# A change to a kernel

A Trainium2 kernel in raw Bass. Each change is traced through the code before it is run; then its result is given, and at the end why.

## The inputs

From the reference program:

~~~python
kernel_name = 'mk_dlrm_tower_d1_rec_r8_0ae9fb'
~~~

The reference program's inputs, by name, type and shape:

~~~text
dense_ctx: float32 [1024, 16]
ids: int32 [1024, 39]
tbl_0: float32 [12500, 16]
tbl_1: float32 [12500, 16]
tbl_2: float32 [1000, 16]
tbl_3: float32 [1000, 16]
tbl_4: float32 [12500, 16]
tbl_5: float32 [1250, 16]
tbl_6: float32 [125000, 16]
tbl_7: float32 [1250, 16]
tbl_8: float32 [1250, 16]
tbl_9: float32 [12500, 16]
tbl_10: float32 [1250, 16]
tbl_11: float32 [125000, 16]
tbl_12: float32 [125000, 16]
tbl_13: float32 [1000, 16]
tbl_14: float32 [12500, 16]
tbl_15: float32 [1250, 16]
tbl_16: float32 [1000, 16]
tbl_17: float32 [12500, 16]
tbl_18: float32 [1000, 16]
tbl_19: float32 [1250, 16]
tbl_20: float32 [12500, 16]
tbl_21: float32 [125000, 16]
tbl_22: float32 [1000, 16]
tbl_23: float32 [1000, 16]
tbl_24: float32 [125000, 16]
tbl_25: float32 [1250, 16]
tbl_26: float32 [125000, 16]
tbl_27: float32 [125000, 16]
tbl_28: float32 [1000, 16]
tbl_29: float32 [12500, 16]
tbl_30: float32 [12500, 16]
tbl_31: float32 [12500, 16]
tbl_32: float32 [1000, 16]
tbl_33: float32 [125000, 16]
tbl_34: float32 [12500, 16]
tbl_35: float32 [1000, 16]
tbl_36: float32 [12500, 16]
tbl_37: float32 [12500, 16]
tbl_38: float32 [12500, 16]
W_top1: float32 [400, 512]
b_top1: float32 [512]
W_top2: float32 [512, 256]
b_top2: float32 [256]
W_top3: float32 [256, 1]
L0_rec_W0: float32 [128, 1521]
L0_rec_b0: float32 [128]
L0_rec_W1: float32 [128, 4992]
L0_rec_b1: float32 [128]
L0_rec_W2: float32 [128, 4992]
L0_rec_b2: float32 [128]
~~~

## The kernel

This version passes the check below. Parts that the changes do not touch are left out, as marked.

~~~python
import concourse.bass as bass
from concourse import mybir
from contextlib import ExitStack
FIELDS, D, H = 39, 16, 128
P = 128
TABLES = FIELDS
def build_tower(nc, dense_ctx, ids, tables, W_top1, b_top1, W_top2, b_top2, W_top3, W0, b0, W1, b1, W2, b2, out):
    f32, f32r, i32 = mybir.dt.float32, mybir.dt.float32r, mybir.dt.int32
    ALU = mybir.AluOpType
    ACT = mybir.ActivationFunctionType
    AX = mybir.AxisListType
    BATCH = ids.shape[0]
    CHUNKS = BATCH // P
    COLS = D * P
    HALF = COLS // 2
    SHIFTS = FIELDS // 2 + 1
    PER_TILE = P // FIELDS
    PAIR_TILES = -(-SHIFTS // PER_TILE)
    SHIFTS_OF = [min(PER_TILE, SHIFTS - PER_TILE * t) for t in range(PAIR_TILES)]
    ROWS_OF = [n * FIELDS for n in SHIFTS_OF]
    BANK = 512
    GROUP = BANK // H
    GROUPS = -(-FIELDS // GROUP)
    SLOTS = 4
    SLOT_COUNT = [16 * sum(SHIFTS_OF[s::SLOTS]) for s in range(SLOTS)]
    RING = 4
    SAMPLES_PER_G = P // D
    G_GROUPS = P // SAMPLES_PER_G
    GCOLS = FIELDS + 1
    M1, M2 = W_top1.shape[1], W_top2.shape[1]
    DENSE = dense_ctx.shape[1]
    ACT_GROUPS = (1, 3, 6, 9)
    WIDTH = [min(GROUP, FIELDS - GROUP * g) for g in range(GROUPS)]
    DVE_BEFORE = [sum(WIDTH[h] for h in range(g) if h not in ACT_GROUPS) for g in range(GROUPS + 1)]
    ACT_BEFORE = [sum(WIDTH[h] for h in range(g) if h in ACT_GROUPS) for g in range(GROUPS + 1)]
    DVE_UNITS, ACT_UNITS = DVE_BEFORE[GROUPS], ACT_BEFORE[GROUPS]
    TERMS = ACT_UNITS + 2
    assert TERMS == 17 and P % FIELDS == P - 3 * FIELDS
    XB_SLICE = 2
    L0_FIRST = 2
    G_FIRST = 3
    Z2_SLICES = {11: (0, 20), 12: (20, FIELDS)}
    H1_SLICE, H2_SLICE, Y_SLICE = 13, 14, 15
    MID = 3
    Y_GROUP = 7
    QUARTERS = 4
    ctx = ExitStack()
    with ctx:
        def sb(name, shape, dt=f32):
            return ctx.enter_context(nc.sbuf_tensor(name, shape, dt))
        def sem(name):
            return ctx.enter_context(nc.semaphore(name))
# ... lines 53 to 55 left out
        v_t = sb("v_t", [PER_TILE * FIELDS, PAIR_TILES, H])
        wtop1 = sb("wtop1", [P, 4, M1])
        wtop2 = sb("wtop2", [P, M1 // P, M2])
        wtop3 = sb("wtop3", [P, M2 // P])
# ... lines 60 to 66 left out
        ident = sb("ident", [P, P])
        own = sb("own", [P, SAMPLES_PER_G])
        dense_t = sb("dense_t", [DENSE, BATCH])
# ... lines 70 to 72 left out
        e_mid = sb("e_mid", [P, 2 * FIELDS, D])
        e_cur = sb("e_cur", [P, FIELDS, D])
        x0_t = sb("x0_t", [2 * FIELDS, COLS])
        x0_rep = sb("x0_rep", [PER_TILE * FIELDS, HALF])
        pairs = sb("pairs", [PER_TILE * FIELDS, SLOTS, HALF])
# ... lines 78 to 81 left out
        x2_r = sb("x2_r", [P, G_GROUPS, H])
        xb = [sb(f"xb{i}", [P, G_GROUPS, FIELDS]) for i in range(3)]
        blocks = sb("blocks", [P, 2, SAMPLES_PER_G, GCOLS])
        g_t = sb("g_t", [P, GCOLS, P])
        z0_part = sb("z0_part", [P, P])
        z0_new = sb("z0_new", [P, P])
        z0_old = sb("z0_old", [P, P])
        z2_sb = sb("z2_sb", [P, P])
        h1_sb = sb("h1_sb", [P, M1 // P, P])
        h2_sb = sb("h2_sb", [P, M2 // P, P])
# ... lines 92 to 96 left out
        ring = ctx.enter_context(nc.psum_tensor("ring", [P, RING, BANK], f32))
        l0_ps = ctx.enter_context(nc.psum_tensor("l0_ps", [P, HALF], f32))
        side = ctx.enter_context(nc.psum_tensor("side", [P, 2, BANK], f32))
        y_dram = out.rearrange("b o -> o b")
        x2_dram = nc.dram_tensor("x2_scratch", [D, P, H], f32, kind="Internal").ap()
# ... lines 102 to 106 left out
        idx_ready, gathered, e_cur_ready, e_mid_ready, xb_moved, xb_kept = (
            sem("idx_ready"), sem("gathered"), sem("e_cur_ready"), sem("e_mid_ready"), sem("xb_moved"),
            sem("xb_kept"))
        x0t_ps, x0t_ready, xb_ps, xb_ready = sem("x0t_ps"), sem("x0t_ready"), sem("xb_ps"), sem("xb_ready")
        rep_in = sem("rep_in")
        pair_in = [sem(f"pair_in{s}") for s in range(SLOTS)]
        pair_made, pair_used = sem("pair_made"), sem("pair_used")
        x1_hi_ready, x1_lo_ready, z0_summed, z0_ready, z0_kept = (
            sem("x1_hi_ready"), sem("x1_lo_ready"), sem("z0_summed"), sem("z0_ready"), sem("z0_kept"))
        y_group, act_group, dve_unit = sem("y_group"), sem("act_group"), sem("dve_unit")
        folded, x2_done = sem("folded"), sem("x2_done")
        x2_out, x2_in = sem("x2_out"), sem("x2_in")
        block_made, g_ps, g_ready = sem("block_made"), sem("g_ps"), sem("g_ready")
        z2_ps, z2_ready, h1_ps, h1_ready, h2_ps, h2_ready, y_ps, y_ready, y_out = (
            sem(n) for n in ("z2_ps", "z2_ready", "h1_ps", "h1_ready", "h2_ps", "h2_ready", "y_ps", "y_ready",
                             "y_out"))
        block = ctx.enter_context(nc.Block())
        def after(eng, semaphore, count):
            if not isinstance(count, int) or count > 0:
                eng.wait_ge(semaphore, count)
        def steps(eng, step):
            step(-1, first=True, layer1=False, following=True, previous=False, gathers=True)
            step(0, layer1=True, following=True, previous=False, gathers=True)
            with eng.Fori(1, CHUNKS - 2) as c:
                step(c, layer1=True, following=True, previous=True, gathers=True)
            step(CHUNKS - 2, layer1=True, following=True, previous=True, gathers=False)
            step(CHUNKS - 1, layer1=True, following=False, previous=True, gathers=False)
            step(CHUNKS, layer1=False, following=False, previous=True, gathers=False)
        SETUP_W1, SETUP_W2 = GROUPS, GROUPS
        SETUP_V = -(-PAIR_TILES // 4)
        SETUP_DENSE = CHUNKS // 4
        SETUP = SETUP_V + SETUP_DENSE + SETUP_W1 + SETUP_W2
        @block.sync
        def _(sp):
            sp.dma_start(ids_sb[:, :, :], ids.rearrange("(c p) f -> p c f", p=P)).then_inc(ids_in, 16)
            sp.dma_start(w0_raw, W0).then_inc(w0_in, 16)
# ... lines 143 to 146 left out
            sp.dma_start(b2_col[:, :], col(b2)).then_inc(small_in, 16)
            sp.dma_start(b1_rows[:, :], b1.rearrange("(o h) -> o h", o=1).to_broadcast([P, H])).then_inc(small_in, 16)
            sp.dma_start(wtop1[:, 0:3, :], W_top1[0:3 * P, :].rearrange("(t p) m -> p t m", p=P)).then_inc(top_in, 16)
            sp.dma_start(wtop1[0:DENSE, 3, :], W_top1[3 * P:, :]).then_inc(top_in, 16)
            sp.dma_start(wtop2[:, :, :], W_top2.rearrange("(t p) m -> p t m", p=P)).then_inc(top_in, 16)
            with nc.allow_non_contiguous_dma(reason="a few hundred words onto the partitions"):
                sp.dma_start(wtop3[:, :], W_top3.rearrange("(t p) o -> p (t o)", p=P)).then_inc(top_in, 16)
                sp.dma_start(btop1[:, :], b_top1.rearrange("(t p) -> p t", p=P)).then_inc(top_in, 16)
                sp.dma_start(btop2[:, :], b_top2.rearrange("(t p) -> p t", p=P)).then_inc(top_in, 16)
            sp.wait_ge(setup_ps, SETUP - SETUP_W2)
            sp.dma_start(w12_raw, W2).then_inc(w2_in, 16)
            def step(c, layer1, following, previous, gathers, first=False):
                def pair_tile(half, t):
                    before = t - SLOTS if t >= SLOTS else (t + SLOTS if t + SLOTS < PAIR_TILES else t) - PAIR_TILES
                    after(sp, pair_used, PAIR_TILES * (2 * (c + 1) + half) + before + 1)
                    for n in range(SHIFTS_OF[t]):
                        s = PER_TILE * t + n
                        sp.dma_start(pairs[n * FIELDS:(n + 1) * FIELDS, t % SLOTS, :],
                                     x0_t[s:s + FIELDS, half * HALF:(half + 1) * HALF]
                                     ).then_inc(pair_in[t % SLOTS], 16)
                def rep(half):
                    after(sp, x0t_ready, 4 * (c + 1) + 2 * half + 2)
                    after(sp, pair_made, PAIR_TILES * (2 * (c + 1) + half))
                    for n in range(PER_TILE):
                        sp.dma_start(x0_rep[n * FIELDS:(n + 1) * FIELDS, :],
                                     x0_t[0:FIELDS, half * HALF:(half + 1) * HALF]).then_inc(rep_in, 16)
                def x2_write(chunk, q):
                    n = D // QUARTERS
                    after(sp, x2_done, D * chunk + n * (q + 1))
                    after(sp, x2_in, 16 * chunk)
                    sp.dma_start(x2_dram[n * q:n * (q + 1), :, :].rearrange("d b h -> b d h"),
                                 x2_s[:, n * q:n * (q + 1), :]).then_inc(x2_out, 16)
                if previous:
                    x2_write(c - 1, QUARTERS - 1)
                    after(sp, x2_out, 16 * QUARTERS * c)
                    after(sp, g_ps, G_GROUPS * (c - 1))
                    sp.dma_start(x2_r[:, :, :],
                                 x2_dram.rearrange("d (b g) h -> (d b) g h", g=G_GROUPS)
                                 ).then_inc(x2_in, 16)
                for half in range(2):
                    if following:
                        rep(half)
                    for t in range(PAIR_TILES):
                        if following:
                            pair_tile(half, t)
                        if layer1 and t == PAIR_TILES // 2 and half == 1:
                            x2_write(c, 1)
                    if layer1:
                        x2_write(c, 2 * half)
                if previous:
                    after(sp, y_ready, c)
                    sp.dma_start(y_dram[:, bass.ds((c - 1) * P, P)], y_sb[0:1, :]).then_inc(y_out, 16)
            steps(sp, step)
            sp.wait_ge(y_out, 16 * CHUNKS)
            sp.wait_ge(x2_out, 16 * QUARTERS * CHUNKS)
        @block.gpsimd
        def _(pool):
            def gather(chunk, f):
                nc.gpsimd.indirect_dma_start(
                    e_in[:, f, :], None, tables[f], bass.IndirectOffsetOnAxis(ap=idx[:, f:f + 1], axis=0)
                ).then_inc(gathered, 16)
            pool.wait_ge(ids_in, 16)
            nc.gpsimd.tensor_copy(idx[:, :], ids_sb[:, 0, :]).then_inc(idx_ready, 1)
            nc.gpsimd.memset(ident[:, :], 0.0).then_inc(zeroed, 1)
            pool.wait_ge(zeroed, 1)
            nc.gpsimd.affine_select(out=ident[:, :], in_=ident[:, :], compare_op=ALU.not_equal, fill=1.0, base=0,
                                    pattern=[[-1, P]], channel_multiplier=1).then_inc(consts_made, 1)
            pool.wait_ge(idx_ready, 1)
            for f in range(FIELDS):
                gather(0, f)
            def step(c, layer1, following, previous, gathers, first=False):
                def next_index():
                    pool.wait_ge(gathered, 16 * FIELDS * (c + 2))
                    nc.gpsimd.tensor_copy(idx[:, :], ids_sb[:, c + 2, :]).then_inc(idx_ready, 1)
                if not layer1:
                    if gathers:
                        next_index()
                        pool.wait_ge(idx_ready, c + 3)
                        pool.wait_ge(e_mid_ready, c + 2)
                        for f in range(FIELDS):
                            gather(c + 2, f)
                    return
                for d in range(D):
                    t = terms[:, d % 2]
                    n = D * c + d
                    after(pool, act_group, len(ACT_GROUPS) * (n + 1))
                    after(pool, dve_unit, DVE_UNITS * (n + 1))
                    if d == 0:
                        after(pool, x2_out, 16 * QUARTERS * c)
                    for i, w in enumerate((8, 4, 2, 1)):
                        nc.gpsimd.tensor_tensor(t[:, 0:w, :], t[:, 0:w, :], t[:, w:2 * w, :],
                                                ALU.add).then_inc(folded, 1)
                        if i == 0 and d == 0 and gathers:
                            next_index()
                            pool.wait_ge(idx_ready, c + 3)
                            pool.wait_ge(e_mid_ready, c + 2)
                        pool.wait_ge(folded, 4 * n + i + 1)
                    nc.gpsimd.tensor_tensor(x2_s[:, d, :], t[:, 0, :], t[:, TERMS - 1, :],
                                            ALU.add).then_inc(x2_done, 1)
                    if gathers:
                        for f in range(3 * d, min(3 * d + 3, FIELDS)):
                            gather(c + 2, f)
            steps(pool, step)
        @block.scalar
        def _(act):
            def setup_copy(batch, dst, rows, width):
                act.wait_ge(setup_ps, batch + 1)
                nc.scalar.activation(dst, ring[0:rows, batch % RING, 0:width], ACT.Copy).then_inc(setup_hi, 1)
            batch = 0
            for q in range(SETUP_V):
# ... lines 257 to 266 left out
            for dst in (w1_hi, w2_t):
                for q in range(GROUPS):
                    n = min(BANK, FIELDS * H - BANK * q)
                    setup_copy(batch, dst[:, BANK * q:BANK * q + n], P, n)
                    batch += 1
            def step(c, layer1, following, previous, gathers, first=False):
                def x1_half(chunk, half):
                    after(act, pair_used, 14 * chunk + 7 * half + 7)
                    after(act, y_group, GROUPS * (D * (chunk - 1) + D // 2 * (half + 1)))
                    nc.scalar.activation(x1_hi[:, half * HALF:(half + 1) * HALF], l0_ps[:, :], ACT.Identity,
                                         bias=b0_col[:, 0:1]).then_inc(x1_hi_ready, 1)
                def side_work(d):
                    e = d - 1
                    if following and 0 <= e < 2:
                        for q in (2 * e, 2 * e + 1):
                            after(act, x0t_ps, 4 * (c + 1) + q + 1)
                            for s in range(SLOTS):
                                after(act, pair_in[s], SLOT_COUNT[s] * 2 * (c + 1))
                            after(act, rep_in, 16 * PER_TILE * 2 * (c + 1))
                            after(act, xb_ps, 2 * (c + 1))
                            nc.scalar.activation(x0_t[:, q * BANK:(q + 1) * BANK], side[0:2 * FIELDS, q % 2, :],
                                                 ACT.Copy).then_inc(x0t_ready, 1)
                    if following and e == XB_SLICE:
                        n = G_GROUPS // 2
                        for q in range(2):
                            after(act, xb_ps, 2 * (c + 1) + q + 1)
                            after(act, xb_kept, c + 1)
                            nc.scalar.activation(xb[0][:, n * q:n * (q + 1), :], side[:, q, 0:n * FIELDS],
                                                 ACT.Copy).then_inc(xb_ready, 1)
                    if following and e == L0_FIRST + PAIR_TILES - 1:
                        x1_half(c + 1, 0)
                    if previous and G_FIRST <= e < G_FIRST + G_GROUPS // 2:
                        for g in (2 * (e - G_FIRST), 2 * (e - G_FIRST) + 1):
                            n = G_GROUPS * (c - 1) + g
                            after(act, g_ps, n + 1)
                            after(act, h1_ps, c - 1)
                            nc.scalar.activation(
                                g_t[:, :, g::G_GROUPS],
                                side[:, g % 2, 0:SAMPLES_PER_G * GCOLS].rearrange("p (b j) -> p j b", j=GCOLS),
                                ACT.Copy).then_inc(g_ready, 1)
                    if previous and e == 12:
                        after(act, z2_ps, c)
                        after(act, h1_ps, c - 1)
                        nc.scalar.activation(z2_sb[:, :], side[:, 0, 0:P], ACT.Identity,
                                             bias=b2_sum[:, 0:1]).then_inc(z2_ready, 1)
                    if previous and e == H1_SLICE:
                        after(act, h1_ps, c)
                        after(act, h2_ps, c - 1)
                        for m in range(M1 // P):
                            last = nc.scalar.activation(h1_sb[:, m, :], side[:, 1, m * P:(m + 1) * P], ACT.Relu,
                                                        bias=btop1[:, m:m + 1])
                        last.then_inc(h1_ready, 1)
                    if previous and e == H2_SLICE:
                        after(act, h2_ps, c)
                        after(act, y_ps, c - 1)
                        for m in range(M2 // P):
                            last = nc.scalar.activation(h2_sb[:, m, :], side[:, 0, m * P:(m + 1) * P], ACT.Relu,
                                                        bias=btop2[:, m:m + 1])
                        last.then_inc(h2_ready, 1)
                if not first:
                    if layer1:
# ... lines 328 to 348 left out
                if previous:
# ... lines 350 to 352 left out
                    after(act, y_out, 16 * (c - 1))
                    nc.scalar.activation(y_sb[0:1, :], side[0:1, 1, 0:P], ACT.Copy).then_inc(y_ready, 1)
            act.wait_ge(small_in, 48)
            act.wait_ge(bias_sums, 2)
# ... lines 357 to 359 left out
        def _(dve):
            dve.wait_ge(w0_in, 16)
            nc.vector.tensor_copy(v_raw[:, 0:FIELDS], w0_raw[:, 0:FIELDS * FIELDS:FIELDS + 1])
            for s in range(1, SHIFTS):
# ... lines 364 to 373 left out
            last.then_inc(v_made, 1)
            dve.wait_ge(small_in, 48)
            nc.vector.tensor_scalar(b0_sum[:, :], b0_col[:, :], float(D), None, ALU.mult).then_inc(bias_sums, 1)
            nc.vector.tensor_scalar(b2_sum[:, :], b2_col[:, :], float(D), None, ALU.mult).then_inc(bias_sums, 1)
            dve.wait_ge(consts_made, 1)
            nc.vector.tensor_reduce(own[:, :], ident[:, :].rearrange("p (d b) -> p b d", d=D), AX.X,
                                    ALU.add).then_inc(own_made, 1)
            dve.wait_ge(own_made, 1)
            for i in range(2):
                nc.vector.tensor_copy(blocks[:, i, :, FIELDS], own[:, :])
            for q in range(GROUPS):
                batch = SETUP_V + SETUP_DENSE + q
                n = min(BANK, FIELDS * H - BANK * q)
                dve.wait_ge(setup_hi, batch + 1)
                nc.vector.tensor_tensor(w1_lo[:, BANK * q:BANK * q + n], ring[:, batch % RING, 0:n],
                                        w1_hi[:, BANK * q:BANK * q + n].bitcast(f32),
                                        ALU.subtract).then_inc(setup_lo, 1)
            def step(c, layer1, following, previous, gathers, first=False):
                def x1_half(chunk, half):
                    x = slice(half * HALF, (half + 1) * HALF)
                    after(dve, x1_hi_ready, 2 * chunk + half + 1)
                    nc.vector.scalar_tensor_tensor(out=x1_lo[:, x], in0=l0_ps[:, :], scalar=b0_col[:, 0:1],
                                                   in1=x1_hi[:, x].bitcast(f32), op0=ALU.add,
                                                   op1=ALU.subtract).then_inc(x1_lo_ready, 1)
                    dst = z0_part if half == 0 else z0_new
                    if half == 1 and not (isinstance(chunk, int) and chunk == 0):
                        after(dve, h1_ps, chunk - 1)
                        nc.vector.tensor_copy(z0_old[:, :], z0_new[:, :]).then_inc(z0_kept, 1)
                        dve.wait_ge(z0_kept, chunk)
                    nc.vector.tensor_reduce(dst[:, :], l0_ps[:, :].rearrange("p (d b) -> p b d", b=P),
                                            AX.X, ALU.add).then_inc(z0_summed, 1)
                    if half == 1:
                        after(dve, z0_summed, 2 * chunk + 2)
                        nc.vector.scalar_tensor_tensor(out=z0_new[:, :], in0=z0_part[:, :], scalar=b0_sum[:, 0:1],
                                                       in1=z0_new[:, :], op0=ALU.add,
                                                       op1=ALU.add).then_inc(z0_ready, 1)
                def side_work(d):
                    if following and d == 0:
                        after(dve, gathered, 16 * FIELDS * (c + 2))
                        after(dve, x0t_ps, 4 * (c + 1))
                        after(dve, e_cur_ready, c + 1)
                        for i in range(2):
                            last = nc.vector.tensor_copy(e_mid[:, i * FIELDS:(i + 1) * FIELDS, :], e_in[:, :, :])
                        last.then_inc(e_mid_ready, 1)
                    if d == 1 and not first and not (isinstance(c, int) and c < 0):
                        if previous:
                            after(dve, xb_kept, c)
                            nc.vector.tensor_copy(xb[2][:, :, :], xb[1][:, :, :]).then_inc(xb_moved, 1)
                        if layer1:
                            after(dve, xb_ready, 2 * (c + 1))
                            after(dve, xb_moved, c)
                            nc.vector.tensor_copy(xb[1][:, :, :], xb[0][:, :, :]).then_inc(xb_kept, 1)
                    if following and d >= L0_FIRST:
                        half, t = divmod(d - L0_FIRST, PAIR_TILES)
                        rows = ROWS_OF[t]
                        s = t % SLOTS
                        k = 2 * (c + 1) + half
                        after(dve, rep_in, 16 * PER_TILE * (k + 1))
                        after(dve, pair_in[s], SLOT_COUNT[s] * k + 16 * sum(SHIFTS_OF[s:t + 1:SLOTS]))
                        nc.vector.tensor_tensor(pairs[0:rows, s, :], x0_rep[0:rows, :], pairs[0:rows, s, :],
                                                ALU.mult).then_inc(pair_made, 1)
                    if following and d == L0_FIRST + PAIR_TILES:
                        x1_half(c + 1, 0)
                    if previous and G_FIRST <= d < G_FIRST + G_GROUPS // 2:
                        if d == G_FIRST:
                            after(dve, xb_moved, c)
                        for g in (2 * (d - G_FIRST), 2 * (d - G_FIRST) + 1):
                            n = G_GROUPS * (c - 1) + g
                            after(dve, g_ps, n - g if g < 2 else n - 1)
                            shape = [P, SAMPLES_PER_G, FIELDS]
                            nc.vector.tensor_tensor(
                                blocks[:, g % 2, :, 0:FIELDS],
                                xb[2][:, g:g + 1, :].to_broadcast(shape),
                                own[:, :].unsqueeze(2).to_broadcast(shape), ALU.mult).then_inc(block_made, 1)
                if layer1:
                    after(dve, act_group, len(ACT_GROUPS) * D * c)
                    after(dve, dve_unit, DVE_UNITS * D * c)
                    after(dve, e_mid_ready, c + 1)
                    nc.vector.tensor_copy(e_cur[:, :, :], e_mid[:, 0:FIELDS, :]).then_inc(e_cur_ready, 1)
                    x1_half(c, 1)
                    dve.wait_ge(e_cur_ready, c + 1)
                for d in range(D):
                    if not layer1:
                        side_work(d)
                        continue
                    n = D * c + d
                    after(dve, x2_done, n - 1)
                    unit = 0
                    for g in range(GROUPS):
                        if g == MID:
                            side_work(d)
                        if g in ACT_GROUPS:
                            continue
                        after(dve, y_group, GROUPS * n + g + 1)
                        for i in range(WIDTH[g]):
                            j = GROUP * g + i
                            y = ring[:, (GROUPS * d + g) % RING, i * H:(i + 1) * H]
# ... lines 471 to 475 left out
                            elif unit == 1:
                                nc.vector.tensor_scalar(acc, y, e_cur[:, j, d:d + 1], None,
                                                        ALU.mult).then_inc(dve_unit, 1)
                            else:
                                after(dve, dve_unit, DVE_UNITS * n + unit - 1)
# ... lines 481 to 486 left out
        def _(pe):
            pe.wait_ge(consts_made, 1)
            batch = 0
            def bank_free(batch):
                after(pe, setup_hi, batch - RING + 1)
                after(pe, setup_lo, min(batch - RING + 1 - SETUP_V - SETUP_DENSE, SETUP_W1))
# ... lines 493 to 514 left out
                    for i, j in enumerate(range(GROUP * q, min(GROUP * (q + 1), FIELDS))):
                        last = nc.tensor.transpose(ring[:, batch % RING, i * H:(i + 1) * H],
                                                   w12_raw[:, j * H:(j + 1) * H], ident[:, :])
                    last.then_inc(setup_ps, 1)
                    batch += 1
            def step(c, layer1, following, previous, gathers, first=False):
                def layer0(d):
                    half, t = divmod(d - L0_FIRST, PAIR_TILES)
                    rows = ROWS_OF[t]
                    n = 2 * (c + 1) + half
                    if t == 0:
                        after(pe, x1_hi_ready, n)
                        after(pe, x1_lo_ready, n)
                        after(pe, z0_summed, n)
                    after(pe, pair_made, PAIR_TILES * n + t + 1)
                    for x in range(0, HALF, BANK):
                        last = nc.tensor.matmul(l0_ps[:, x:x + BANK], v_t[0:rows, t, :], pairs[0:rows, t % SLOTS, x:x + BANK],
                                                start=(t == 0), stop=(t == PAIR_TILES - 1))
                    last.then_inc(pair_used, 1)
                def layer_y():
                    after(pe, h2_ready, c)
                    for k in range(M2 // P):
                        last = nc.tensor.matmul(side[0:1, 1, 0:P], wtop3[:, k:k + 1], h2_sb[:, k, :],
                                                start=(k == 0), stop=(k == M2 // P - 1))
                    last.then_inc(y_ps, 1)
                def end_of_slice(d):
                    if following and d < 2:
                        if d == 0:
                            after(pe, e_mid_ready, c + 2)
                            after(pe, h2_ready, c - 1)
                            after(pe, y_ready, c - 1)
                        for q in (2 * d, 2 * d + 1):
                            after(pe, x0t_ready, 4 * (c + 1) + q - 1)
                            for i in range(4):
                                last = nc.tensor.transpose(side[0:2 * FIELDS, q % 2, i * P:(i + 1) * P],
                                                           e_mid[:, :, 4 * q + i], ident[:, :])
                            last.then_inc(x0t_ps, 1)
                    if following and d == XB_SLICE:
                        n = G_GROUPS // 2
                        if not layer1:
                            after(pe, x0t_ready, 4 * (c + 1) + 4)
                        for q in range(2):
                            for i in range(n):
                                r = q * n + i
                                last = nc.tensor.transpose(side[:, q, i * FIELDS:(i + 1) * FIELDS],
                                                           x0_t[0:FIELDS, r::G_GROUPS],
                                                           ident[0:FIELDS, 0:FIELDS])
                            last.then_inc(xb_ps, 1)
                    if previous and G_FIRST <= d < G_FIRST + G_GROUPS // 2:
                        if d == G_FIRST:
                            after(pe, x2_in, 16 * c)
                            if not (isinstance(c, int) and c >= CHUNKS - 1):
                                after(pe, xb_ready, 2 * (c + 2))
                            after(pe, h2_ready, c - 1)
                            after(pe, y_ready, c - 1)
                        for g in (2 * (d - G_FIRST), 2 * (d - G_FIRST) + 1):
                            n = G_GROUPS * (c - 1) + g
                            after(pe, block_made, n + 1)
                            if g >= 2:
                                after(pe, g_ready, n - 1)
                            nc.tensor.matmul(side[:, g % 2, 0:SAMPLES_PER_G * GCOLS], x2_r[:, g, :],
                                             blocks[:, g % 2, :, :].rearrange("p b j -> p (b j)"),
                                             start=True, stop=True).then_inc(g_ps, 1)
                    if previous and d in Z2_SLICES:
                        j0, j1 = Z2_SLICES[d]
                        after(pe, g_ready, G_GROUPS * c)
                        for j in range(j0, j1):
                            last = nc.tensor.matmul(side[:, 0, 0:P], w2_t[:, j * H:(j + 1) * H], g_t[:, j, :],
                                                    start=(j == 0), stop=(j == FIELDS - 1))
                        if j1 == FIELDS:
                            last.then_inc(z2_ps, 1)
                    if previous and d == H1_SLICE:
                        after(pe, z2_ready, c)
                        after(pe, z0_ready, c)
                        if layer1:
                            after(pe, z0_kept, c)
                        z0 = z0_old if layer1 else z0_new
                        for m in range(M1 // P):
                            for k, z in enumerate((z0[:, :], g_t[:, FIELDS, :], z2_sb[:, :],
                                                   dense_t[:, bass.ds((c - 1) * P, P)])):
                                rows = DENSE if k == 3 else P
                                last = nc.tensor.matmul(side[:, 1, m * P:(m + 1) * P],
                                                        wtop1[0:rows, k, m * P:(m + 1) * P], z,
                                                        start=(k == 0), stop=(k == 3))
                        last.then_inc(h1_ps, 1)
                    if previous and d == H2_SLICE:
                        after(pe, h1_ready, c)
                        for m in range(M2 // P):
                            for k in range(M1 // P):
                                last = nc.tensor.matmul(side[:, 0, m * P:(m + 1) * P],
                                                        wtop2[:, k, m * P:(m + 1) * P], h1_sb[:, k, :],
                                                        start=(k == 0), stop=(k == M1 // P - 1))
                        last.then_inc(h2_ps, 1)
                    if previous and not layer1 and d == Y_SLICE:
                        layer_y()
                    if following and d >= L0_FIRST:
                        layer0(d)
                for d in range(D):
                    if layer1:
                        if d % (D // 2) == 0:
                            k = 2 * c + d // (D // 2) + 1
                            after(pe, x1_hi_ready, k)
                            after(pe, x1_lo_ready, k)
                        x = slice(d * P, (d + 1) * P)
                        for g in range(GROUPS):
                            if previous and d == Y_SLICE and g == Y_GROUP:
                                layer_y()
                            width = WIDTH[g] * H
                            w = slice(g * BANK, g * BANK + width)
                            if following and d == XB_SLICE and g == GROUPS - 1:
                                after(pe, x0t_ready, 4 * (c + 1) + 4)
                            slice_before, b = (D * c + d, g - RING) if g >= RING else (D * c + d - 1, g - RING + GROUPS)
                            if b in ACT_GROUPS:
                                after(pe, act_group, len(ACT_GROUPS) * slice_before
                                      + sum(h <= b for h in ACT_GROUPS))
                            else:
                                after(pe, dve_unit, DVE_UNITS * slice_before + DVE_BEFORE[b + 1])
                            acc = ring[:, (GROUPS * d + g) % RING, 0:width]
                            nc.tensor.matmul(acc, x1_hi[:, x], w1_hi[:, w], start=True, stop=False)
                            nc.tensor.matmul(acc, x1_hi[:, x], w1_lo[:, w], start=False, stop=False)
                            nc.tensor.matmul(acc, x1_lo[:, x], w1_hi[:, w], start=False,
                                             stop=True).then_inc(y_group, 1)
                    end_of_slice(d)
            pe.wait_ge(top_in, 96)
            pe.wait_ge(setup_hi, SETUP)
            pe.wait_ge(setup_lo, SETUP_W1)
            steps(pe, step)
_TABLES = [f"tbl_{f}" for f in range(TABLES)]
_INS = (["dense_ctx", "ids"] + _TABLES + ["W_top1", "b_top1", "W_top2", "b_top2", "W_top3"]
        + [f"L0_rec_{kind}{layer}" for layer in range(3) for kind in "Wb"])
def kernel(**inputs):
# ... lines 646 to 651 left out
    for name in _INS:
        a = _np.ascontiguousarray(inputs[name])
        arrays[f"in_{name}"] = a
        aps[name] = nc.dram_tensor(f"in_{name}", a.shape, _mybir.dt.from_np(a.dtype), kind="ExternalInput").ap()
    batch = arrays["in_ids"].shape[0]
    out = nc.dram_tensor("out_y", (batch, 1), _mybir.dt.float32, kind="ExternalOutput").ap()
# ... lines 658 to 662 left out
~~~

## The check

Each version is built for the chip and then run in the instruction-level simulator with its race detector on. The run must end, and the outputs must be finite and agree with the reference within bounds. A version can fail by a data race, a semaphore race, a deadlock, NaN or inf, wrong values, a read of memory that it has not written, or a refusal by the build. The simulator fills memory that was never written with NaN and refuses most reads of bytes that still belong to an earlier tile.

## Change 1, to the kernel above

~~~diff
--- before.py
+++ after.py
@@ -36,13 +36,16 @@
     DVE_UNITS, ACT_UNITS = DVE_BEFORE[GROUPS], ACT_BEFORE[GROUPS]
     TERMS = ACT_UNITS + 2
     assert TERMS == 17 and P % FIELDS == P - 3 * FIELDS
+    TWO_AT = (4, 8)
     XB_SLICE = 2
-    L0_FIRST = 2
+    L0_FIRST, L0_AT = 2, (2, 6)
     G_FIRST = 3
-    Z2_SLICES = {11: (0, 20), 12: (20, FIELDS)}
-    H1_SLICE, H2_SLICE, Y_SLICE = 13, 14, 15
+    Z2_SLICES, Z2_AT_ONCE = (11, 12), 2
+    H1_SLICE, H1_AT = 13, (1, 3, 5, 8)
+    H2_SLICE = 14
+    Y_SLICE, Y_AT = 15, 7
     MID = 3
-    Y_GROUP = 7
+    PAIR_MID, BLOCK_MID = 3, 6
     QUARTERS = 4
     ctx = ExitStack()
     with ctx:
@@ -407,7 +410,23 @@
                         nc.vector.scalar_tensor_tensor(out=z0_new[:, :], in0=z0_part[:, :], scalar=b0_sum[:, 0:1],
                                                        in1=z0_new[:, :], op0=ALU.add,
                                                        op1=ALU.add).then_inc(z0_ready, 1)
-                def side_work(d):
+                def make_blocks(d):
+                    if previous and G_FIRST <= d < G_FIRST + G_GROUPS // 2:
+                        if d == G_FIRST:
+                            after(dve, xb_moved, c)
+                        for g in (2 * (d - G_FIRST), 2 * (d - G_FIRST) + 1):
+                            n = G_GROUPS * (c - 1) + g
+                            after(dve, g_ps, n - g if g < 2 else n - 1)
+                            shape = [P, SAMPLES_PER_G, FIELDS]
+                            nc.vector.tensor_tensor(
+                                blocks[:, g % 2, :, 0:FIELDS],
+                                xb[2][:, g:g + 1, :].to_broadcast(shape),
+                                own[:, :].unsqueeze(2).to_broadcast(shape), ALU.mult).then_inc(block_made, 1)
+                def side_work(d, g):
+                    if g == BLOCK_MID:
+                        make_blocks(d)
+                    if g != PAIR_MID:
+                        return
                     if following and d == 0:
                         after(dve, gathered, 16 * FIELDS * (c + 2))
                         after(dve, x0t_ps, 4 * (c + 1))
@@ -434,17 +453,6 @@
                                                 ALU.mult).then_inc(pair_made, 1)
                     if following and d == L0_FIRST + PAIR_TILES:
                         x1_half(c + 1, 0)
-                    if previous and G_FIRST <= d < G_FIRST + G_GROUPS // 2:
-                        if d == G_FIRST:
-                            after(dve, xb_moved, c)
-                        for g in (2 * (d - G_FIRST), 2 * (d - G_FIRST) + 1):
-                            n = G_GROUPS * (c - 1) + g
-                            after(dve, g_ps, n - g if g < 2 else n - 1)
-                            shape = [P, SAMPLES_PER_G, FIELDS]
-                            nc.vector.tensor_tensor(
-                                blocks[:, g % 2, :, 0:FIELDS],
-                                xb[2][:, g:g + 1, :].to_broadcast(shape),
-                                own[:, :].unsqueeze(2).to_broadcast(shape), ALU.mult).then_inc(block_made, 1)
                 if layer1:
                     after(dve, act_group, len(ACT_GROUPS) * D * c)
                     after(dve, dve_unit, DVE_UNITS * D * c)
@@ -453,15 +461,14 @@
                     x1_half(c, 1)
                     dve.wait_ge(e_cur_ready, c + 1)
                 for d in range(D):
-                    if not layer1:
-                        side_work(d)
-                        continue
                     n = D * c + d
-                    after(dve, x2_done, n - 1)
+                    if layer1:
+                        after(dve, x2_done, n - 1)
                     unit = 0
                     for g in range(GROUPS):
-                        if g == MID:
-                            side_work(d)
+                        side_work(d, g)
+                        if not layer1:
+                            continue
                         if g in ACT_GROUPS:
                             continue
                         after(dve, y_group, GROUPS * n + g + 1)
@@ -518,110 +525,113 @@
                     last.then_inc(setup_ps, 1)
                     batch += 1
             def step(c, layer1, following, previous, gathers, first=False):
-                def layer0(d):
+                def layer0(d, g):
                     half, t = divmod(d - L0_FIRST, PAIR_TILES)
                     rows = ROWS_OF[t]
                     n = 2 * (c + 1) + half
-                    if t == 0:
-                        after(pe, x1_hi_ready, n)
-                        after(pe, x1_lo_ready, n)
-                        after(pe, z0_summed, n)
-                    after(pe, pair_made, PAIR_TILES * n + t + 1)
-                    for x in range(0, HALF, BANK):
-                        last = nc.tensor.matmul(l0_ps[:, x:x + BANK], v_t[0:rows, t, :], pairs[0:rows, t % SLOTS, x:x + BANK],
-                                                start=(t == 0), stop=(t == PAIR_TILES - 1))
-                    last.then_inc(pair_used, 1)
-                def layer_y():
-                    after(pe, h2_ready, c)
-                    for k in range(M2 // P):
-                        last = nc.tensor.matmul(side[0:1, 1, 0:P], wtop3[:, k:k + 1], h2_sb[:, k, :],
-                                                start=(k == 0), stop=(k == M2 // P - 1))
-                    last.then_inc(y_ps, 1)
-                def end_of_slice(d):
-                    if following and d < 2:
-                        if d == 0:
-                            after(pe, e_mid_ready, c + 2)
+                    x = L0_AT.index(g) * BANK
+                    if x == 0:
+                        if t == 0:
+                            after(pe, x1_hi_ready, n)
+                            after(pe, x1_lo_ready, n)
+                            after(pe, z0_summed, n)
+                        after(pe, pair_made, PAIR_TILES * n + t + 1)
+                    last = nc.tensor.matmul(l0_ps[:, x:x + BANK], v_t[0:rows, t, :],
+                                            pairs[0:rows, t % SLOTS, x:x + BANK],
+                                            start=(t == 0), stop=(t == PAIR_TILES - 1))
+                    if x:
+                        last.then_inc(pair_used, 1)
+                def side_work(d, g):
+                    if following and d < 2 and g in TWO_AT:
+                        if d == 0 and g == TWO_AT[0]:
                             after(pe, h2_ready, c - 1)
                             after(pe, y_ready, c - 1)
-                        for q in (2 * d, 2 * d + 1):
-                            after(pe, x0t_ready, 4 * (c + 1) + q - 1)
-                            for i in range(4):
-                                last = nc.tensor.transpose(side[0:2 * FIELDS, q % 2, i * P:(i + 1) * P],
-                                                           e_mid[:, :, 4 * q + i], ident[:, :])
-                            last.then_inc(x0t_ps, 1)
-                    if following and d == XB_SLICE:
-                        n = G_GROUPS // 2
+                            after(pe, e_mid_ready, c + 2)
+                        q = 2 * d + TWO_AT.index(g)
+                        after(pe, x0t_ready, 4 * (c + 1) + q - 1)
+                        for i in range(4):
+                            last = nc.tensor.transpose(side[0:2 * FIELDS, q % 2, i * P:(i + 1) * P],
+                                                       e_mid[:, :, 4 * q + i], ident[:, :])
+                        last.then_inc(x0t_ps, 1)
+                    if following and d == XB_SLICE and g in TWO_AT:
                         if not layer1:
                             after(pe, x0t_ready, 4 * (c + 1) + 4)
-                        for q in range(2):
-                            for i in range(n):
-                                r = q * n + i
-                                last = nc.tensor.transpose(side[:, q, i * FIELDS:(i + 1) * FIELDS],
-                                                           x0_t[0:FIELDS, r::G_GROUPS],
-                                                           ident[0:FIELDS, 0:FIELDS])
-                            last.then_inc(xb_ps, 1)
-                    if previous and G_FIRST <= d < G_FIRST + G_GROUPS // 2:
-                        if d == G_FIRST:
-                            after(pe, x2_in, 16 * c)
+                        q = TWO_AT.index(g)
+                        n = G_GROUPS // 2
+                        for i in range(n):
+                            r = q * n + i
+                            last = nc.tensor.transpose(side[:, q, i * FIELDS:(i + 1) * FIELDS],
+                                                       x0_t[0:FIELDS, r::G_GROUPS],
+                                                       ident[0:FIELDS, 0:FIELDS])
+                        last.then_inc(xb_ps, 1)
+                    if previous and G_FIRST <= d < G_FIRST + G_GROUPS // 2 and g in TWO_AT:
+                        r = 2 * (d - G_FIRST) + TWO_AT.index(g)
+                        if r == 0:
                             if not (isinstance(c, int) and c >= CHUNKS - 1):
                                 after(pe, xb_ready, 2 * (c + 2))
                             after(pe, h2_ready, c - 1)
                             after(pe, y_ready, c - 1)
-                        for g in (2 * (d - G_FIRST), 2 * (d - G_FIRST) + 1):
-                            n = G_GROUPS * (c - 1) + g
-                            after(pe, block_made, n + 1)
-                            if g >= 2:
-                                after(pe, g_ready, n - 1)
-                            nc.tensor.matmul(side[:, g % 2, 0:SAMPLES_PER_G * GCOLS], x2_r[:, g, :],
-                                             blocks[:, g % 2, :, :].rearrange("p b j -> p (b j)"),
-                                             start=True, stop=True).then_inc(g_ps, 1)
+                            after(pe, x2_in, 16 * c)
+                        n = G_GROUPS * (c - 1) + r
+                        after(pe, block_made, n + 1)
+                        if r >= 2:
+                            after(pe, g_ready, n - 1)
+                        nc.tensor.matmul(side[:, r % 2, 0:SAMPLES_PER_G * GCOLS], x2_r[:, r, :],
+                                         blocks[:, r % 2, :, :].rearrange("p b j -> p (b j)"),
+                                         start=True, stop=True).then_inc(g_ps, 1)
                     if previous and d in Z2_SLICES:
-                        j0, j1 = Z2_SLICES[d]
-                        after(pe, g_ready, G_GROUPS * c)
-                        for j in range(j0, j1):
+                        if d == Z2_SLICES[0] and g == 0:
+                            after(pe, g_ready, G_GROUPS * c)
+                        j0 = Z2_AT_ONCE * (GROUPS * Z2_SLICES.index(d) + g)
+                        for j in range(j0, min(j0 + Z2_AT_ONCE, FIELDS)):
                             last = nc.tensor.matmul(side[:, 0, 0:P], w2_t[:, j * H:(j + 1) * H], g_t[:, j, :],
                                                     start=(j == 0), stop=(j == FIELDS - 1))
-                        if j1 == FIELDS:
-                            last.then_inc(z2_ps, 1)
-                    if previous and d == H1_SLICE:
-                        after(pe, z2_ready, c)
-                        after(pe, z0_ready, c)
+                            if j == FIELDS - 1:
+                                last.then_inc(z2_ps, 1)
+                    if previous and d == H1_SLICE and g in H1_AT:
+                        m = H1_AT.index(g)
+                        if m == 0:
+                            after(pe, z2_ready, c)
+                            after(pe, z0_ready, c)
+                            if layer1:
+                                after(pe, z0_kept, c)
+                        z0 = z0_old if layer1 else z0_new
+                        for k, z in enumerate((z0[:, :], g_t[:, FIELDS, :], z2_sb[:, :],
+                                               dense_t[:, bass.ds((c - 1) * P, P)])):
+                            rows = DENSE if k == 3 else P
+                            last = nc.tensor.matmul(side[:, 1, m * P:(m + 1) * P],
+                                                    wtop1[0:rows, k, m * P:(m + 1) * P], z,
+                                                    start=(k == 0), stop=(k == 3))
+                        if m == M1 // P - 1:
+                            last.then_inc(h1_ps, 1)
+                    if previous and d == H2_SLICE and g in TWO_AT:
+                        after(pe, h1_ready, c)
+                        m = TWO_AT.index(g)
+                        for k in range(M1 // P):
+                            last = nc.tensor.matmul(side[:, 0, m * P:(m + 1) * P],
+                                                    wtop2[:, k, m * P:(m + 1) * P], h1_sb[:, k, :],
+                                                    start=(k == 0), stop=(k == M1 // P - 1))
+                        if m == M2 // P - 1:
+                            last.then_inc(h2_ps, 1)
+                    if previous and d == Y_SLICE and g == Y_AT:
+                        after(pe, h2_ready, c)
+                        for k in range(M2 // P):
+                            last = nc.tensor.matmul(side[0:1, 1, 0:P], wtop3[:, k:k + 1], h2_sb[:, k, :],
+                                                    start=(k == 0), stop=(k == M2 // P - 1))
+                        last.then_inc(y_ps, 1)
+                    if following and d >= L0_FIRST and g in L0_AT:
+                        layer0(d, g)
+                for d in range(D):
+                    if layer1 and d % (D // 2) == 0:
+                        k = 2 * c + d // (D // 2) + 1
+                        after(pe, x1_hi_ready, k)
+                        after(pe, x1_lo_ready, k)
+                    x = slice(d * P, (d + 1) * P)
+                    for g in range(GROUPS):
                         if layer1:
-                            after(pe, z0_kept, c)
-                        z0 = z0_old if layer1 else z0_new
-                        for m in range(M1 // P):
-                            for k, z in enumerate((z0[:, :], g_t[:, FIELDS, :], z2_sb[:, :],
-                                                   dense_t[:, bass.ds((c - 1) * P, P)])):
-                                rows = DENSE if k == 3 else P
-                                last = nc.tensor.matmul(side[:, 1, m * P:(m + 1) * P],
-                                                        wtop1[0:rows, k, m * P:(m + 1) * P], z,
-                                                        start=(k == 0), stop=(k == 3))
-                        last.then_inc(h1_ps, 1)
-                    if previous and d == H2_SLICE:
-                        after(pe, h1_ready, c)
-                        for m in range(M2 // P):
-                            for k in range(M1 // P):
-                                last = nc.tensor.matmul(side[:, 0, m * P:(m + 1) * P],
-                                                        wtop2[:, k, m * P:(m + 1) * P], h1_sb[:, k, :],
-                                                        start=(k == 0), stop=(k == M1 // P - 1))
-                        last.then_inc(h2_ps, 1)
-                    if previous and not layer1 and d == Y_SLICE:
-                        layer_y()
-                    if following and d >= L0_FIRST:
-                        layer0(d)
-                for d in range(D):
-                    if layer1:
-                        if d % (D // 2) == 0:
-                            k = 2 * c + d // (D // 2) + 1
-                            after(pe, x1_hi_ready, k)
-                            after(pe, x1_lo_ready, k)
-                        x = slice(d * P, (d + 1) * P)
-                        for g in range(GROUPS):
-                            if previous and d == Y_SLICE and g == Y_GROUP:
-                                layer_y()
                             width = WIDTH[g] * H
                             w = slice(g * BANK, g * BANK + width)
-                            if following and d == XB_SLICE and g == GROUPS - 1:
+                            if following and d == XB_SLICE and g == TWO_AT[0]:
                                 after(pe, x0t_ready, 4 * (c + 1) + 4)
                             slice_before, b = (D * c + d, g - RING) if g >= RING else (D * c + d - 1, g - RING + GROUPS)
                             if b in ACT_GROUPS:
@@ -634,7 +644,7 @@
                             nc.tensor.matmul(acc, x1_hi[:, x], w1_lo[:, w], start=False, stop=False)
                             nc.tensor.matmul(acc, x1_lo[:, x], w1_hi[:, w], start=False,
                                              stop=True).then_inc(y_group, 1)
-                    end_of_slice(d)
+                        side_work(d, g)
             pe.wait_ge(top_in, 96)
             pe.wait_ge(setup_hi, SETUP)
             pe.wait_ge(setup_lo, SETUP_W1)
~~~

### Trace

1. The diff, hunk by hunk.
 - Constants: adds `TWO_AT = (4, 8)`, `L0_AT = 2, 6`, `Z2_AT_ONCE`, `H1_AT`, `Y_AT = 7`, `PAIR_MID, BLOCK_MID = 3, 6`; removes `Y_GROUP`.
 - Vector queue: block building becomes `make_blocks(d)`, run at `g == BLOCK_MID`; touches `blocks`, `block_made`, `g_ps`, `xb_moved`.
 - Vector queue: `side_work(d, g)` is called at every g; the rest of it runs at `g == PAIR_MID` (3). The old block lines are deleted.
 - Vector loop: steps without `layer1` walk g too.
 - Tensor queue: `end_of_slice(d)` becomes `side_work(d, g)` after each group's three matmuls; touches `side` banks 0 and 1, `l0_ps`, and the semaphores `x0t_ps`, `xb_ps`, `g_ps`, `z2_ps`, `h1_ps`, `h2_ps`, `y_ps`, `pair_used`.
 - Tensor loop: the `x0t_ready` wait of slice 2 moves from g = 9 to g = 4.

2. Numbers. GROUP = 512/128 = 4 and GROUPS = 10, with nine groups of width 4 and one of width 3. Groups 1, 3, 6, 9 belong to the scalar queue and 0, 2, 4, 5, 7, 8 to the vector queue, so DVE_UNITS = 24. PER_TILE = 3, SHIFTS = 20, PAIR_TILES = 7, SAMPLES_PER_G = 8, G_GROUPS = 16. Block slices are d = 3 to 10, two blocks each.

3. Transposes of `e_mid`, d = 0. Does the tensor queue at g = 4 starve the vector queue that makes `e_mid`? The tensor queue waits `e_mid_ready, c + 2` after issuing groups 0 to 4. The vector queue reaches `e_mid` at g = 3, needing `y_group` only for groups 0 and 2. Those are out, so this wait is met. Slice 1, q = 2 needs one x0t copy, done by the scalar queue at `e = 0`, its slice 1. The scalar group loop is in the lines left out, so the exact point there is not shown.

4. Layer 0 in step c = 0, d = 2, g = 2. The tensor queue waits `pair_made, PAIR_TILES * n + t + 1` with n = 2, t = 0, that is 15. It has issued `y_group` for slice groups 0, 1, 2. The vector queue does groups 0 and 2, then at g = 3 multiplies the pair tile. It needs nothing past group 2, so it proceeds. `pair_used` now sits on the second bank's matmul only. The Trainium skill's TensorE page states that matmuls start and complete in program order, so the increment at g = 6 covers the matmul at g = 2.

5. Bank accumulation. Do interleaved groups clear each other's bits? The two `l0_ps` halves are 512 fp32 columns each, one bank apiece, and t = 0 starts each once. Z2 accumulates in `side` bank 0 over slices 11 and 12: j0 runs 0, 2, ..., 18 then 20, ..., 38, and `min(j0 + Z2_AT_ONCE, FIELDS)` gives the last trip j = 38 alone, which carries `z2_ps`. The ring matmuls between them use other banks. H1 finishes one m before the next starts in bank 1; the PSUM page says a start clears bits and not data. No conflict appears here.

6. Blocks, first in a step with both `previous` and `layer1`, c = 1, d = 3. The tensor order inside the slice is: group matmuls of g, then `side_work(d, g)`. At g = 4, `r = 2 * (d - G_FIRST) + TWO_AT.index(g)` = 0. Before the matmul come the `xb_ready`, `x2_in` and other waits, then `after(pe, block_made, n + 1)` with n = 16·0 + 0, so `block_made` ≥ 1. No block has been made before: steps −1 and 0 have `previous=False`.
 At this point n of the slice is 16·1 + 3 = 19, and `y_group` can stand at most at 10·19 + 5 = 195, groups 0 to 4 of the slice.

7. Can the vector queue raise `block_made` with `y_group` at 195? Its slice runs: `side_work(3, 0)` returns; group 0 needs 191; group 1 skipped; group 2 needs 193; at g = 3 pairs are made; group 3 skipped; g = 4 needs `GROUPS * n + g + 1` = 195, which can be met; g = 5 is not in ACT_GROUPS, so the printed `after(dve, y_group, GROUPS * n + g + 1)` needs 196. Only after group 5 does the loop reach g = 6, where `if g == BLOCK_MID: make_blocks(d)` makes block 0.
 The 196th `y_group` increment comes from the tensor queue's group 5 matmuls, issued after `side_work(3, 4)`. That call is held at `block_made` ≥ 1. The two queues wait on each other.

8. Is there another source? `block_made` is incremented only in `make_blocks`, and `y_group` only on the `x1_lo` matmul. Could an earlier slice have made block 0? `make_blocks` needs `G_FIRST <= d`, so slice 3 is the first, and its r values match the tensor queue's r for the same slice. Could the matmul of group 5 pass the wait? The wait stands on the tensor queue ahead of it; the TensorE page allows only weight loads to be pulled ahead, while matmuls keep program order. The earlier form ran blocks after all ten groups of the slice, with block making at vector g = 3, so that cycle was not there.
 Later slices would have the same shape: at d = 4, r = 2 needs a block made after group 5 of slice 4.

9. Does the cycle need a hidden line? The group-5 wait precedes the unit loop and is printed, and so are both sides of the block handshake. Partly left out (scalar `step`) affects only points before this.
 Such a point: d = 9, g = 2 waits `x1_hi_ready`, given by the scalar queue in its slice 9; and slice 13, g = 1 waits `z2_ready`, given in scalar slice 13. If the scalar queue took its group-3 wait before its side work, those would hang too. The lines are not printed, and neither is needed for the finding.

10. Remaining places. H2 at slice 14, g = 4 and 8 waits `h1_ready`, from scalar slice 14. `Y_AT` = 7 in slice 15 waits `h2_ready`, from scalar slice 15. The added matmul operands are slices of the same buffers as before, so no new operand form appears. In step CHUNKS, without `layer1`, the vector queue has no `y_group` waits and blocks pass freely; only steps with `layer1` and `previous` lock.

11. Weighing. Steps −1 and 0 run no block code, so the first step with both flags is where execution should stop, at slice 3, on every schedule: the tensor queue at `block_made`, the vector queue at `y_group` 196. No race or value fault found stands ahead of it, and any scalar-side stall in step 9 would be a hang as well. The forecast is a deadlock.

Verdict before the run: it deadlocks (chance of passing: 3 in 100).

### Result

The version deadlocked.

~~~text
DeadlockException: Deadlock detected!
simulate(): machine quiescent with 13 timeline(s) still parked — deadlock:
  Core 0: PE waits for DVE, DVE waits for PE.
  The program has branches, so an instruction said to be still to come may never run.
  Core 0: PE is stuck at I-10137 (Matmult, kernel.py:579): block_made (Sem144) is 0 and must be >= 1. DVE I-5427 (TensorTensor, kernel.py:421) would add 1, but comes 9 instructions after I-5408, where DVE is stuck; 63 more instructions would add to it.
  Core 0: DVE is stuck at I-5408 (RegisterAlu, just before kernel.py:488): y_group (Sem137) is 195 and must be >= 196. PE I-9827 (Matmult, kernel.py:645) adds 1 on each pass of its loop, and PE is stuck in that loop at I-10137; 479 more instructions would add to it.
  Core 0: SP is stuck at I-261 (DMACopy, kernel.py:167): pair_used (Sem131) is 29 and must be >= 30. PE I-10061 (Matmult, kernel.py:539) adds 1 on each pass of its loop, and PE is stuck in t
~~~

## Trying a fix

Step 7 of the trace found this fault: PE holds at `block_made` 0 before group 5, while DVE holds at `y_group` 195 of 196 and reaches `make_blocks` only at `BLOCK_MID` = 6. `BLOCK_MID` = 4 asks only for groups 0 and 2. The same shape may stand at slice 11, `g == 0`: `g_ready` comes from scalar slice 11, which likely takes group 1 first.

~~~diff
--- before.py
+++ after.py
@@ -41,10 +41,10 @@
     L0_FIRST, L0_AT = 2, (2, 6)
     G_FIRST = 3
-    Z2_SLICES, Z2_AT_ONCE = (11, 12), 2
+    Z2_SLICES, Z2_AT_ONCE = (11, 12), 3
     H1_SLICE, H1_AT = 13, (1, 3, 5, 8)
     H2_SLICE = 14
     Y_SLICE, Y_AT = 15, 7
     MID = 3
-    PAIR_MID, BLOCK_MID = 3, 6
+    PAIR_MID, BLOCK_MID = 3, 4
     QUARTERS = 4
     ctx = ExitStack()
@@ -581,8 +581,8 @@
                                          start=True, stop=True).then_inc(g_ps, 1)
                     if previous and d in Z2_SLICES:
-                        if d == Z2_SLICES[0] and g == 0:
+                        if d == Z2_SLICES[0] and g == 1:
                             after(pe, g_ready, G_GROUPS * c)
-                        j0 = Z2_AT_ONCE * (GROUPS * Z2_SLICES.index(d) + g)
-                        for j in range(j0, min(j0 + Z2_AT_ONCE, FIELDS)):
+                        j0 = Z2_AT_ONCE * (GROUPS * Z2_SLICES.index(d) + g - 1)
+                        for j in range(max(j0, 0), min(j0 + Z2_AT_ONCE, FIELDS)):
                             last = nc.tensor.matmul(side[:, 0, 0:P], w2_t[:, j * H:(j + 1) * H], g_t[:, j, :],
                                                     start=(j == 0), stop=(j == FIELDS - 1))
~~~

Blocks are made before DVE waits for group 4, so PE's wait after group 4 is met in every block slice. Z2 now starts after group 1 of slice 11; thirteen trips of three cover j = 0 to 38, ending at slice 12, g = 3, and the empty trips issue nothing. The remaining risk is the left-out scalar loop: slice 13, g = 1 also needs it. Step 0 passed slice 9, g = 2, which makes a later stall less likely. Chance of passing: 85 in 100.

The patched version passed the check.

The run confirms that every block handshake closes with `BLOCK_MID` = 4; the patched version was not run on a chip. The patch cures the deadlock and adds no wait. It gives up some spreading. Group 3 belongs to the scalar queue, so on the vector queue both blocks now follow the pair work directly, in the same order as before change 1; the tensor queue's side work stays spread over the groups. Z2 issues three matmuls a group instead of two. The Z2 shift guessed at left-out scalar lines, and no run tested it alone, so its need is unproven.

## Why change 1 failed

The rule comes from the code: on in-order queues, before it signals a product, a producer may wait for no group that its consumer issues only after waiting for that product. Before the change, `end_of_slice(d)` consumed the blocks after all ten groups of the slice, and the vector queue made them at `MID` = 3, having waited in that slice only for groups 0 and 2, which the tensor queue issues ahead of its wait for the blocks.

A chip would hang too: the Trainium skill's page on debugging hangs lists an unsatisfiable set of semaphore waits as a cause.

The trace in hindsight. The forecast was right. Step 7 decided it, and step 8 closed the other sources.

Step 9 is false where it says the unprinted lines affect "only points before this": `z2_ready` is awaited under `previous`, so its first slice 13 is in step `c = 1`, ten slices after the stop.

Step 9's two doubts rested on the scalar queue's left-out lines. The wait at d = 9, g = 2 is settled for this version, since step 0 holds it and the run went on to step 1. The wait at slice 13, g = 1 is not reached in the failing run; the patched version keeps `H1_AT` and ended, so it is settled there.

The trace did not weigh the `g_ready` wait at slice 11, g = 0, which rests on the same lines. The patched version moved it to g = 1, so whether it would have held at g = 0 stays open.

To carry over. When side work on two in-order queues is interleaved among the groups of a shared loop, check for each handshake that the producer's last group wait before it is no later than the last group the consumer has issued at its wait.
